# A change to a kernel

A Trainium2 kernel in raw Bass for eight cores. Each change is traced through the code before it is run; then its result is given, and at the end why.

## The inputs

From the reference program:

~~~python
kernel_name = 'mk_decoder_preln_d2_seqx_r4_160f4c'
~~~

The reference program's inputs, by name, type and shape, before any split over the cores:

~~~text
x: float32 [8, 256, 256]
ctx_768: float32 [8, 256, 192]
mask_BxS2_bk0: bool [8, 256]
L0_attn_in_proj_w: float32 [1024, 256]
L0_attn_conv_w: float32 [512, 4]
L0_attn_conv_b: float32 [512]
L0_attn_x_proj_w: float32 [96, 512]
L0_attn_dt_proj_w: float32 [512, 64]
L0_attn_dt_proj_b: float32 [512]
L0_attn_A_log: float32 [512, 16]
L0_attn_D: float32 [512]
L0_attn_conv_w_b: float32 [512, 4]
L0_attn_conv_b_b: float32 [512]
L0_attn_x_proj_w_b: float32 [96, 512]
L0_attn_dt_proj_w_b: float32 [512, 64]
L0_attn_dt_proj_b_b: float32 [512]
L0_attn_A_b_log: float32 [512, 16]
L0_attn_D_b: float32 [512]
L0_attn_out_proj_w: float32 [256, 512]
L0_xattn_ln1_g: float32 [256]
L0_xattn_ln1_b: float32 [256]
L0_xattn_ln2_g: float32 [192]
L0_xattn_ln2_b: float32 [192]
L0_xattn_Wq: float32 [256, 256]
L0_xattn_bq: float32 [256]
L0_xattn_Wk: float32 [192, 256]
L0_xattn_bk: float32 [256]
L0_xattn_Wv: float32 [192, 256]
L0_xattn_bv: float32 [256]
L0_xattn_Wo: float32 [256, 256]
L0_xattn_bo: float32 [256]
L0_ffn_weight: float32 [256, 256]
L1_attn_W_DQ: float32 [256, 32]
L1_attn_b_DQ: float32 [32]
L1_attn_W_UQ: float32 [32, 1024]
L1_attn_b_UQ: float32 [1024]
L1_attn_W_DKV: float32 [256, 32]
L1_attn_b_DKV: float32 [32]
L1_attn_W_UK: float32 [32, 1024]
L1_attn_b_UK: float32 [1024]
L1_attn_W_UV: float32 [32, 1024]
L1_attn_b_UV: float32 [1024]
L1_attn_W_QR: float32 [32, 256]
L1_attn_b_QR: float32 [256]
L1_attn_W_KR: float32 [256, 32]
L1_attn_b_KR: float32 [32]
L1_attn_W_O: float32 [1024, 256]
L1_attn_b_O: float32 [256]
L1_xattn_ln_x_g: float32 [192]
L1_xattn_ln_x_b: float32 [192]
L1_xattn_ln_l_g: float32 [256]
L1_xattn_ln_l_b: float32 [256]
L1_xattn_qn_g: float32 [64]
L1_xattn_kn_g: float32 [64]
L1_xattn_Wq: float32 [256, 256]
L1_xattn_Wkv: float32 [512, 192]
L1_xattn_Wlkv: float32 [512, 256]
L1_xattn_Wo: float32 [256, 256]
L1_xattn_bo: float32 [256]
L1_ffn_U1: float32 [256, 64]
L1_ffn_V1: float32 [64, 1024]
L1_ffn_b1: float32 [1024]
L1_ffn_U2: float32 [1024, 64]
L1_ffn_V2: float32 [64, 256]
L1_ffn_b2: float32 [256]
~~~

## The kernel

This version passes the check below. Parts that the changes do not touch are left out, as marked.

~~~python
from contextlib import ExitStack
import concourse.bass as bass
from concourse import mybir
F32 = mybir.dt.float32
U8 = mybir.dt.uint8
BF16 = mybir.dt.bfloat16
ALU = mybir.AluOpType
ACT = mybir.ActivationFunctionType
AX_X = mybir.AxisListType.X
P = 128
NCORES = 8
SEQ, DM = 256, 256
T = SEQ // P
EPS = 1e-5
BANK = 512
DIN, NSTATE, TAPS, RANK = 512, 16, 4, 64
# ... lines 17 to 24 left out
STEPS = 2 * NSTATE
# ... lines 26 to 30 left out
LAG = 3
D_STEPS = (2, 3, 5, 7)
DC = 192
CK = (P, DC - P)
# ... lines 35 to 56 left out
CONTEXT = (("lcols", (P, NLCOLS)), ("ctx", (P, T, DC)), ("wk0", (P, 2, E0)), ("wv0", (P, 2, E0)), ("wq0", (P, 2, E0)),
           ("wq0t", (P, 2, DM)), ("wo0", (P, 2, DM)), ("wkv1", (P, 2, 2 * DM)), ("out_w", (P, CH, DM)))
# ... lines 59 to 78 left out
def made_before(step, vector):
    return sum(by_vector(k) == vector for k in range(step))
def state_of(step):
    d = step // NSTATE
    place = made_before(step, by_vector(step)) - made_before(d * NSTATE, by_vector(step))
# ... lines 84 to 100 left out
SEMAPHORES = """vv x_in head_in in_x_in in_z_in proj_in_0 proj_in_1 context_in layers_in rows_in mask_in
# ... lines 102 to 106 left out
    decay_ready inject_pool inject_act injected scanned c_mm read_dve read_pool y_summed
    spare_mm spare_saved gate_ready gated gated_turned gated_act gated_dve k1c_mm k1c_saved v1c_saved k1c_turned k1c_t_saved outproj_mm
# ... lines 109 to 116 left out
def decoder_kernel(nc, dram):
    with ExitStack() as stack:
# ... lines 119 to 126 left out
        lcols, ctx_sb, wk0, wv0, wq0, wq0t, wo0, wkv1 = (w[n] for n in "lcols ctx wk0 wv0 wq0 wq0t wo0 wkv1".split())
# ... lines 128 to 137 left out
        ones = sb("ones", [P, P])
# ... lines 139 to 170 left out
        c1_t = sb("c1_t", [P, 2, SEQ])
        context_kv = carve(sb("context_kv", [P, 4 * SEQ]), (("k0_t", (P, 2, SEQ)), ("v0_t", (P, 2, SEQ))))
        after_diag = carve(xc_region, (("gq_t", (P, 2, SEQ)), ("vo", (P, T, DM))))
# ... lines 174 to 176 left out
        k0_t, v0_t, gq_t, vo = context_kv["k0_t"], context_kv["v0_t"], after_diag["gq_t"], after_diag["vo"]
# ... lines 178 to 191 left out
        scales = sb("scales", [P, 4])
# ... lines 193 to 222 left out
        CB, SPARE = BK[6], BK[7]
# ... lines 224 to 252 left out
        SPARE_JOBS = (("du_0", (4,)), ("du_1", (6,)), ("qb", (8,)), ("c_turn", (10,)), ("k0", (12, 12, 13, 14)),
                      ("v0", (16, 16, 17, 18)), ("gq", (20, 20, 21, 22)), ("kb", (24, 24)), ("vo", (26, 26, 27, 28)))
        JOBS = [*(name for name, _ in SPARE_JOBS), "ternary"]
        FILLED = {step: (name, steps) for name, steps in SPARE_JOBS for step in steps}
        EMPTIED = {min(steps[-1] + DBUF, STEPS - 1): name for name, steps in SPARE_JOBS}
        def job(name):
            return JOBS.index(name)
# ... lines 260 to 289 left out
        def _(pool):
            pool.memset(half_c[:, :], -0.5).then_inc(s["consts"], 1)
            pool.memset(ones[:, :], 1.0).then_inc(s["consts"], 1)
# ... lines 293 to 313 left out
            def inject_turned(step):
                d, n = step // NSTATE, state_of(step)
                if step == NSTATE:
                    pool.wait_ge(s["bt_saved"], 2)
                    pool.wait_ge(s["spare_saved"], job("du_1") + 1)
# ... lines 319 to 338 left out
            for step in range(STEPS):
                if step + 2 < STEPS and not by_scalar(step + 2):
# ... lines 341 to 352 left out
            pool.wait_ge(s["scanned"], counted(STEPS - 1))
            pool.tensor_tensor(buv_rep[:, :, :], ones[:, 0:LAT].unsqueeze(1).broadcast_to([P, NH, LAT]),
                               lcols[:, COLS["buv"][0]:COLS["buv"][0] + NH].unsqueeze(2).broadcast_to([P, NH, LAT]), ALU.mult).then_inc(s["w_lat"], 1)
            pool.wait_ge(s["injected"], counted(STEPS - 1))
# ... lines 357 to 359 left out
            pool.wait_ge(s["y_summed"], STEPS + 1)
# ... lines 361 to 375 left out
            pool.wait_ge(s["rows_in"], 16)
            add_bias(0, "bo0")
            pool.wait_ge(s["bias_folded"], 1)
            add_bias(2, "bo")
            for quad in (1, 2):
                pool.wait_ge(s["rinv"], quad + 1)
                for r in range(4):
                    p_row = pexp_of(quad)[:, r * SEQ:(r + 1) * SEQ]
                    pool.tensor_scalar(p_row, p_row, rinv[:, r % 2, 2 * quad + r // 2:2 * quad + r // 2 + 1], 1.0, ALU.mult, ALU.mult).then_inc(s["p_normed_pool"], 1)
            add_bias(3, "bo1")
            for head in range(H1):
                quad = PAIRS + head
                pool.wait_ge(s["rinv"], quad + 1)
                for t in range(T if head < H1 - 1 else 1):
                    p_row = pexp_of(quad)[:, t * 2 * SEQ:(t + 1) * 2 * SEQ]
                    pool.tensor_scalar(p_row, p_row, rinv[:, t, head:head + 1], 1.0, ALU.mult, ALU.mult).then_inc(s["p_normed_pool"], 1)
            inverse_root(4)
            add_bias(4, "b2")
        @block.scalar
        def _(act):
            act.preload_act_table_set("exp_and_others")
            act.wait_ge(s["head_in"], 16)
            act.activation(a_exp[:, :, :], cols[:, :, C_ALOG:NCOLS], ACT.Exp).then_inc(s["a_exped"], 1)
            act.wait_ge(s["m_turned"], 1)
            act.activation(norm_t[:, 0, :], BK[6][:, 0:SEQ], ACT.Copy).then_inc(s["norm_t_saved"], 1)
            act.preload_act_table(ACT.Silu)
            act.wait_ge(s["pads"], 2 * CH + 1)
            def conv_first(d, c):
                at = PAD * 2 if d else 0
                act.activation(xc[d][:, c, :], xpad[c][:, at:at + SEQ], ACT.Identity, bias=cols[:, d, C_CONVB + c:C_CONVB + c + 1],
                               scale=cols[:, d, C_CONVW + TAPS * c:C_CONVW + TAPS * c + 1]).then_inc(s["conv_first"], 1)
            def conv_silu(d, c):
                act.wait_ge(s["conv_sum"], d * CH + c + 1)
                act.activation(xc[d][:, c, :], xc[d][:, c, :], ACT.Silu).then_inc(s["xc_ready"], 1)
            def softplus(d, h):
                act.wait_ge(s["dt_mm"], 2 * d + h + 1)
                act.activation(half(delta[d], h), half(DT[d], h), ACT.Exp).then_inc(s["vv"],1); act.wait_ge(s["vv"],2*d+h+1); act.activation(half(delta[d], h), half(delta[d], h), ACT.Ln, bias=1.0).then_inc(s["delta_ready"], 1)
            for c in range(CH):
                act.wait_ge(s["inproj_mm"], c + 1)
                conv_first(0, c)
                conv_first(1, c)
            for c in range(CH):
                conv_silu(0, c)
            act.wait_ge(s["xproj_mm"], 1)
            act.activation(xdbl[0:XD, 0, :], BK[6][0:XD, 0:SEQ], ACT.Copy).then_inc(s["xdbl_saved"], 1)
            for c in range(CH):
                conv_silu(1, c)
            act.preload_act_table_set("natural_log_exp_and_others")
            for d in range(2):
                for h in range(2):
                    softplus(d, h)
            act.preload_act_table_set("exp_and_others")
            def copy(dst, src, **more):
                return act.activation(dst, src, ACT.Identity if more else ACT.Copy, **more)
            def copy_scaled(dst, src, scale):
                return act.activation(dst, src, ACT.Copy, scale=scale)
            def spare(name):
                act.wait_ge(s["spare_mm"], job(name) + 1)
                if name == "c_turn":
                    for dst, g, b in ((c0_t, "ln2_g", "ln2_b"), (c1_t, "lnx_g", "lnx_b")):
                        for c in range(2):
                            n = CK[c]
                            last = copy(dst[0:n, c, :], SPARE[0:n, c * SEQ:(c + 1) * SEQ], scale=col(g, c, n), bias=col(b, c, n))
                elif name in ("du_0", "du_1"):
                    h = ("du_0", "du_1").index(name)
                    last = copy(du_t[1][:, :, 2 * h * P:(2 * h + 2) * P], SPARE.rearrange("p (t e) -> p t e", t=T))
                elif name in ("k0", "v0"):
                    dst, bias = {"k0": (k0_t, "bk"), "v0": (v0_t, "bv")}[name]
                    for e in range(2):
                        last = copy(dst[:, e, :], SPARE[:, e * SEQ:(e + 1) * SEQ], bias=col(bias, e))
                elif name == "gq":
                    act.wait_ge(s["gq_scaled"], 1)
                    for c in range(2):
                        last = act.activation(gq_t[:, c, :], SPARE[:, c * SEQ:(c + 1) * SEQ], ACT.Copy, scale=g_sc[:, c:c + 1])
                elif name == "qb":
                    for e in range(2):
                        copy(qb[:, e:e + 1], SPARE[:, e:e + 1], bias=col("bq", e))
                    last = copy(bkv_twice[:, :], SPARE[:, 2:3])
                elif name == "kb":
                    last = act.activation(kb_row[:, :], SPARE[0:1, 0:SEQ], ACT.Copy, scale=sc_attn0)
# ... lines 456 to 462 stand in the diff
                if step >= INJ:
                    act.wait_ge(s["injected"], counted(step - INJ))
                if d:
                    act.wait_ge(s["spare_saved"], job("du_1") + 1)
                    act.wait_ge(s["bt_saved"], 2)
                else:
                    act.wait_ge(s["du_t_saved"], 2)
                for t in range(T):
                    last = copy_scaled(inject[:, step % INJ, :].rearrange("p (t e) -> p t e", t=T)[:, t, :], du_t[d][:, t, :], bt[:, d, t, n:n + 1])
                last.then_inc(s["inject_act"], 1)
            act.wait_ge(s["a_ready"], 1)
            for step in range(STEPS):
                d, n = divmod(step, NSTATE)
                if by_scalar(step):
                    inject_turned(step)
                lo, hi = (1, SEQ) if d == 0 else (0, SEQ - 1)
                if step in EMPTIED:
                    spare(EMPTIED[step])
                if step == 9:
                    act.wait_ge(s["c_shifted"], 1)
                    for t in range(T):
                        copy(c_norm[:, t, :], ctx_sb[:, t, :], scale=c_rstd[:, t:t + 1], bias=c_shift[:, t:t + 1]).then_inc(s["c_normed"], 1)
                if n < DBUF:
                    act.wait_ge(s["strip"], DBUF * d + n + 1)
                if step >= DBUF:
                    act.wait_ge(s["scanned"], counted(step - DBUF))
                for c in range(CH):
                    at = c * NSTATE + state_of(step)
                    if n == 0 and c % 2 == 0:
                        act.wait_ge(s["delta_ready"], 2 * d + c // 2 + 1)
                    last = act.activation(chunks(decay[step % DBUF])[:, c, lo:hi], chunks(delta[d])[:, c, lo:hi], ACT.Exp,
                                          scale=a_neg[:, d, at:at + 1])
                    if step == 0 and c % 2:
                        last.then_inc(s["decay_ready"], 1)
                if step:
                    last.then_inc(s["decay_ready"], 1)
            act.preload_act_table(ACT.Silu)
            act.wait_ge(s["z_saved"], 2)
            for h in range(2):
                act.activation(half(gate, h), half(gate, h), ACT.Silu).then_inc(s["gate_ready"], 1)
            act.preload_act_table_set("natural_log_exp_and_others")
            act.wait_ge(s["layers_in"], 16)
            act.activation(tern[:, 0, :], wf.rearrange("p c n -> p (c n)"), ACT.Abs, accum_out=scales[:, 0:1]).then_inc(s["abs_done"], 1)
            spare("ternary")
            act.wait_ge(s["gated_turned"], 1)
            copy(gated[:, 0, :, :].rearrange("p c k -> p (c k)"), half(D[2], 0)).then_inc(s["gated_act"], 1)
            def inverse_root(n, t):
                twice = n in (0, 3)
                act.wait_ge(s["moments"], T * n + t + 1)
                act.activation(var[:, t:t + 1], moments[:, t, 1:2], ACT.Ln, scale=1.0 + EPS if twice else 1.0,
                               bias=eps_c[:, 1:2] if twice else eps_c[:, 0:1]).then_inc(s["var"], 1)
                act.wait_ge(s["var"], T * n + t + 1)
                act.activation(rstd[:, t:t + 1], var[:, t:t + 1], ACT.Exp, scale=-0.5).then_inc(s["rstd"], 1)
            act.wait_ge(s["consts"], 4)
            for t in range(T):
                inverse_root(0, t)
            act.wait_ge(s["k1c_mm"], 1)
            copy(k1c[:, :, :].rearrange("p t d -> p (t d)"), SPARE)
            act.activation(c_sq[:, :], SPARE, ACT.Square).then_inc(s["k1c_saved"], 1)
            def turned(n, g=None, b=None):
                act.wait_ge(s["turned"], T * n + 1)
                if g is None:
                    act.activation(x_t[:, :, 0:P], BK[4][:, 0:2 * P].rearrange("p (c k) -> p c k", c=2), ACT.Copy).then_inc(s["turned_act"], 1)
                else:
                    act.activation(x_t[:, 0, 0:P], BK[4][:, 0:P], ACT.Identity, scale=col(g), bias=col(b))
                    act.activation(x_t[:, 1, 0:P], BK[4][:, P:2 * P], ACT.Identity, scale=col(g, 1), bias=col(b, 1)).then_inc(s["turned_act"], 1)
            def exps(quad, sp, n, keys):
                if quad >= PAIRS:
                    act.wait_ge(s["max_scaled"], quad - PAIRS + 1)
                if 2 <= quad < PAIRS + 2:
                    act.wait_ge(s["p_turned"], quad - 1)
                for r in range(n):
                    if quad < PAIRS:
                        act.wait_ge(s["neg_ready"], quad + 1)
                    c, h = (r % 2, 2 * quad + r // 2) if quad < PAIRS else (r, quad - PAIRS)
                    scale = 1.0 if quad < PAIRS else q_rms[:, c, h:h + 1]
                    act.activation(pexp_of(quad)[:, r * keys:(r + 1) * keys], sp[:, r * keys:(r + 1) * keys], ACT.Exp, scale=scale,
                                   bias=negm_of(quad)[:, r:r + 1], accum_out=rsum[:, c, h:h + 1]).then_inc(s["pexp"], 1)
            def heads_out(products, bank):
                act.wait_ge(s["pv_mm"], products)
# ... lines 543 to 551 left out
            act.wait_ge(s["k1c_mm"], 2)
            copy(v1[:, 0:2, :].rearrange("p t d -> p (t d)"), BK[4]).then_inc(s["v1c_saved"], 1)
# ... lines 554 to 556 left out
            copy(k1_t[:, :, 0:SEQ], SPARE.rearrange("p (c k) -> p c k", c=2)).then_inc(s["k1c_t_saved"], 1)
# ... lines 558 to 630 left out
        def _(pe):
            def rows_times(dst, src_t, weight, lo=0, n=DM, kp=(P, P)):
                for t in range(T):
                    for c in range(2):
                        last = pe.matmul(dst[:, t * n:(t + 1) * n], src_t[0:kp[c], c, t * P:(t + 1) * P], weight[0:kp[c], c, lo:lo + n],
                                         start=c == 0, stop=c == 1)
                return last
            def cols_times(dst, weight, src_t, kp=(P, P)):
                for e in range(2):
                    for c in range(2):
                        last = pe.matmul(dst[:, e * SEQ:(e + 1) * SEQ], weight[0:kp[c], c, e * P:(e + 1) * P], src_t[0:kp[c], c, :],
                                         start=c == 0, stop=c == 1)
                return last
            spin = ones[:, :].bitcast(BF16)
# ... lines 645 to 652 left out
                        last = pe.transpose(banks[c][0:n, at + t * P:at + (t + 1) * P], src[:, t, c * P:c * P + n], ident[:, :])
                return last
            pe.wait_ge(s["consts"], 2)
            keep_warm(22, BK[6])
            pe.wait_ge(s["head_in"], 16)
            for c in range(2):
                for t in range(T):
                    pe.wait_ge(s["m_normed"], t + 1)
                    last = pe.transpose(BK[6 + c][:, t * P:(t + 1) * P], m_norm[:, t, c * P:(c + 1) * P], ident[:, :])
                last.then_inc(s["m_turned"], 1)
            pe.wait_ge(s["in_x_in"], 16)
            pe.wait_ge(s["norm_t_saved"], 2)
            pe.wait_ge(s["pads"], 2 * CH + 1)
            for m in range(CH):
                if m == 2:
                    pe.wait_ge(s["conv_first"], 2)
                for c in range(2):
                    last = pe.matmul(xpad[m][:, PAD:PAD + SEQ], in_x[:, c, m * P:(m + 1) * P], norm_t[:, c, :], start=c == 0, stop=c == 1)
                last.then_inc(s["inproj_mm"], 1)
            for sums, n in ((1, 6), (2, 6), (3, 6)):
                pe.wait_ge(s["conv_sum"], sums)
                keep_warm(n, BK[6])
            def x_proj(d):
                if d:
                    pe.wait_ge(s["xdbl_saved"], d)
                for c in range(CH):
                    pe.wait_ge(s["xc_ready"], d * CH + c + 1)
                    last = pe.matmul(BK[6][0:XD, 0:SEQ], xp_w[:, d, c, :], xc[d][:, c, :], start=c == 0, stop=c == CH - 1)
                last.then_inc(s["xproj_mm"], 1)
            def dt_proj(dst, d, c):
                return pe.matmul(dst, dt_w[0:ONES_ROW + 1, d, c * P:(c + 1) * P], xdbl[0:ONES_ROW + 1, d, :], start=True, stop=True)
            def b_turned(d):
                pe.wait_ge(s["xdbl_saved"], d + 1)
                if d:
                    pe.wait_ge(s["bt_saved"], d)
                for t in range(T):
                    at = (d * T + t) * 2 * NSTATE
                    last = pe.transpose(SPARE[:, at:at + 2 * NSTATE], xdbl[RANK:RANK + 2 * NSTATE, d, t * P:(t + 1) * P],
                                        ident[RANK:RANK + 2 * NSTATE, RANK:RANK + 2 * NSTATE])
                last.then_inc(s["bt_mm"], 1)
            def dt_products(d):
                for h in range(2):
                    for c in range(2 * h, 2 * h + 2):
                        last = dt_proj(DT[d][:, c * SEQ:(c + 1) * SEQ], d, c)
                    last.then_inc(s["dt_mm"], 1)
            pe.wait_ge(s["proj_in_0"], 32)
            x_proj(0)
            pe.wait_ge(s["xdbl_saved"], 1)
            dt_products(0)
            b_turned(0)
            for sums in (5, 7):
                pe.wait_ge(s["conv_sum"], sums)
                keep_warm(4, BK[6])
            pe.wait_ge(s["proj_in_1"], 32)
            x_proj(1)
            pe.wait_ge(s["xdbl_saved"], 2)
            pe.wait_ge(s["conv_sum"], 2 * CH)
            dt_products(1)
            def spare_begins(name):
                k = job(name)
                if k:
                    pe.wait_ge(s["spare_saved"], k)
                if name == "qb":
                    pe.wait_ge(s["context_in"], 16)
                elif name == "c_turn":
                    pe.wait_ge(s["c_normed"], T)
                elif name in ("du_0", "du_1"):
                    pe.wait_ge(s["du_ready"], 2 + ("du_0", "du_1").index(name) + 1)
                elif name == "ternary":
                    pe.wait_ge(s["abs_done"], 1)
            def spare_whole(name):
                spare_begins(name)
                if name == "c_turn":
                    last = turn_rows((SPARE, SPARE), c_norm, DC)
                elif name in ("du_0", "du_1"):
                    last = du_turn(1, ("du_0", "du_1").index(name), SPARE)
                elif name == "qb":
                    for e in range(2):
                        for c in range(2):
                            pe.matmul(SPARE[:, e:e + 1], wq0[:, c, e * P:(e + 1) * P], col("ln1_b", c), start=c == 0, stop=c == 1)
# ... lines 733 to 739 stand in the diff
                dst = SPARE[:, a * SEQ:(a + 1) * SEQ]
                if name in ("k0", "v0"):
                    weight = {"k0": wk0, "v0": wv0}[name]
                    return pe.matmul(dst, weight[0:CK[c], c, a * P:(a + 1) * P], c0_t[0:CK[c], c, :], start=c == 0, stop=c == 1)
                if name == "gq":
                    return pe.matmul(dst, wq0t[:, c, a * P:(a + 1) * P], k0_t[:, c, :], start=c == 0, stop=c == 1)
                if name == "kb":
                    return pe.matmul(SPARE[0:1, 0:SEQ], qb[:, i:i + 1], k0_t[:, i, :], start=i == 0, stop=i == 1)
                return pe.matmul(dst, v0_t[:, c, a * P:(a + 1) * P], wo0[:, c, :], start=c == 0, stop=c == 1)
            def spare_with(step):
                name, steps = FILLED[step]
                if len(steps) == 1:
                    spare_whole(name)
                    return
                if step == steps[0]:
                    spare_begins(name)
                for i in range(len(steps)):
                    if steps[i] == step:
                        last = spare_product(name, i)
                if step == steps[-1]:
                    last.then_inc(s["spare_mm"], 1)
            def c_row(step):
                k = made_before(step, True)
                if k:
                    pe.wait_ge(s["read_dve"], k)
                at = RANK + NSTATE + state_of(step)
                pe.matmul(CB[:, 0:SEQ], ident[RANK:RANK + 2 * NSTATE, at:at + 1].broadcast_to([2 * NSTATE, P]),
                          xdbl[RANK:RANK + 2 * NSTATE, step // NSTATE, :], start=True, stop=True).then_inc(s["c_mm"], 1)
            def du_turn(d, h, bank):
                for t in range(T):
                    for i in range(2):
                        last = pe.transpose(bank[:, t * 2 * P + i * P:t * 2 * P + (i + 1) * P], chunks(du[d])[:, 2 * h + i, t * P:(t + 1) * P], ident[:, :])
                return last
            def injected(step, lo, hi):
                for c in range(lo, hi):
                    for t in range(T):
                        last = pe.transpose(INJECT[step % 2][:, c * SEQ + t * P:c * SEQ + (t + 1) * P],
                                            inject[:, step % INJ, t * DIN + c * P:t * DIN + (c + 1) * P], ident[:, :])
                last.then_inc(s["injected"], 1)
            def inject_step(step):
                if by_scalar(step):
                    pe.wait_ge(s["inject_act"], injected_by(step, True))
                else:
                    pe.wait_ge(s["inject_pool"], injected_by(step, False))
                if step == 1:
                    pe.wait_ge(s["delta_ready"], 4)
                else:
                    pe.wait_ge(s["scanned"], counted(step - 2))
                injected(step, 0, CH)
            def summed(step, t):
                for c in range(CH):
                    last = pe.matmul(half(Y, t)[:, c * P:(c + 1) * P], chunks(readout[:, step % RO, :])[:, c, t * P:(t + 1) * P], ident[:, :],
                                     start=False, stop=step == STEPS - 1, is_transpose=True, skip_group_check=True)
                return last
            def sum_step(step):
                if by_vector(step):
                    pe.wait_ge(s["read_dve"], made_before(step + 1, True))
                else:
                    pe.wait_ge(s["read_pool"], made_before(step + 1, False))
                for t in range(T):
                    last = summed(step, t)
                last.then_inc(s["y_summed"], 1)
            def z_product(t, c):
                last = pe.matmul(half(Y, t), norm_t[:, c, t * P:(t + 1) * P], in_z[:, c, :], start=c == 0, stop=c == 1)
                if c == 1:
                    last.then_inc(s["z_mm"], 1)
            pe.wait_ge(s["in_z_in"], 16)
            for h in range(2):
                pe.wait_ge(s["du_ready"], h + 1)
                du_turn(0, h, half(D[1], h)).then_inc(s["du_turned"], 1)
                if h == 0:
                    z_product(0, 0)
            z_product(0, 1)
            b_turned(1)
            for h in range(2):
                pe.wait_ge(s["inject_pool"], h + 1)
                pe.wait_ge(s["du_t_saved"], 2)
                injected(0, 2 * h, 2 * h + 2)
                z_product(1, h)
            def y_begins():
                pe.wait_ge(s["z_saved"], 2)
                for t in range(T):
                    pe.matmul(half(Y, t), spin[:, 0::2], spin.unsqueeze(1).broadcast_to([P, 2, SEQ]), start=True, stop=False, skip_group_check=True)
            def x_times_d(c):
                for t in range(T):
                    for d in range(2):
                        pe.matmul(half(Y, t)[:, c * P:(c + 1) * P], xc[d][:, c, t * P:(t + 1) * P], d_diag[:, d, c, :], start=False, stop=False, skip_group_check=True)
            for step in range(STEPS):
                if step + 1 < STEPS:
                    inject_step(step + 1)
                if by_vector(step):
                    c_row(step)
                if step == 2:
                    y_begins()
                    pe.wait_ge(s["diag_ready"], 2)
                if step >= LAG:
                    sum_step(step - LAG)
                if step in D_STEPS:
# ... lines 838 to 845 stand in the diff
            spare_whole("ternary")
            for t in range(T):
                pe.wait_ge(s["gated"], t + 1)
                for c in range(CH):
                    last = pe.transpose(half(D[2], t)[:, c * P:(c + 1) * P], gated_t[:, t * DIN + c * P:t * DIN + (c + 1) * P], ident[:, :])
                last.then_inc(s["gated_turned"], 1)
            for t in range(T):
                if t == 0:
                    pe.wait_ge(s["gated_act"], 1)
                else:
                    pe.wait_ge(s["gated_dve"], 1)
                for c in range(CH):
                    last = pe.matmul(BK[2 + t][:, 0:DM], gated[:, t, c, :], out_w[:, c, :], start=c == 0, stop=c == CH - 1)
                last.then_inc(s["outproj_mm"], 1)
            def turn(n):
                for t in range(T):
                    pe.wait_ge(s["normed"], T * n + t + 1)
                    for c in range(2):
                        last = pe.transpose(BK[4 + t][:, c * P:(c + 1) * P], nrm[:, t, c * P:(c + 1) * P], ident[:, :])
                    last.then_inc(s["turned"], 1)
            def tile_turned(n, t):
                if t == 0:
# ... lines 868 to 875 stand in the diff
            for t in range(T):
                tile_turned(0, t)
                for c in range(2):
                    last = pe.matmul(BK[t][:, 0:SEQ], x_t[:, c, t * P:(t + 1) * P], gq_t[:, c, :], start=False, stop=c == 1,
                                     skip_group_check=True)
                last.then_inc(s["score0"], 1)
            def context_values(t):
                for c in range(2):
                    last = pe.matmul(BK[4][:, t * DM:(t + 1) * DM], c1_t[0:CK[c], c, t * P:(t + 1) * P], wkv1[0:CK[c], c, DM:2 * DM],
                                     start=c == 0, stop=c == 1)
                return last
            context_values(0)
            pe.wait_ge(s["k1c_saved"], 1)
            for c in range(T):
                pe.wait_ge(s["exp0"], c + 1)
                for k in range(2):
                    last = pe.transpose(BK[6 + k][:, c * P:(c + 1) * P],
                                        pe_[:, 0, c * SEQ + k * P:c * SEQ + (k + 1) * P], ident[:, :])
            last.then_inc(s["p0_turned"], 1)
            keep_warm(5, BK[2])
            pe.wait_ge(s["p0_act"], 1)
            pe.wait_ge(s["p0_dve"], 1)
            p0 = p_t[:, 0, 0:2 * SEQ].rearrange("p (k q) -> p k q", k=2)
            for t in range(T):
                for k in range(2):
                    last = pe.matmul(BK[2 + t][:, 0:DM], p0[:, k, t * P:(t + 1) * P], vo[:, k, :], start=k == 0, stop=k == 1)
                last.then_inc(s["out0_mm"], 1)
            context_values(1).then_inc(s["k1c_mm"], 1)
            pe.wait_ge(s["k1c_normed"], 1)
            turn_rows((SPARE, SPARE), k1c).then_inc(s["k1c_turned"], 1)
            pe.wait_ge(s["x_added"], 2 * T)
            for h in range(NH):
                at = h * (LAT + 1)
                last = pe.matmul(BK[2][QROW:QROW + LAT + 1, at:at + LAT + 1], uq_t[:, h, :], uk_t[:, h, :], start=True, stop=True)
            last.then_inc(s["fold_mm"], 1)
            pe.wait_ge(s["v1c_saved"], 1)
            turn(1)
            keep_warm(2, BK[3])
            pe.wait_ge(s["tern_ready"], 1)
            for t in range(T):
                tile_turned(1, t)
                for c in range(2):
                    last = pe.matmul(BK[t][:, 0:DM], x_t[:, c, t * P:(t + 1) * P], wf[:, c, :], start=c == 0, stop=c == 1)
                last.then_inc(s["ffn0_mm"], 1)
            for h in range(NH):
                at = h % 4 * LAT
                last = pe.matmul(BK[6][at:at + LAT, h // 4 * DM:(h // 4 + 1) * DM], uv_t[:, h, :], w_o[:, h, :], start=True, stop=True)
            last.then_inc(s["fold_mm"], 1)
            pe.wait_ge(s["w_lat"], 4)
            pe.wait_ge(s["k1c_t_saved"], 1)
            for h in range(NH):
                at = h % 4 * LAT
                last = pe.matmul(BK[7][at:at + LAT, 0:DM], buv_rep[:, h, :], w_o[:, h, :], start=h < 4, stop=h >= 4)
            last.then_inc(s["fold_mm"], 1)
            turn(2)
            keep_warm(3, BK[2])
            pe.wait_ge(s["x_added"], 3 * T)
            for t in range(T):
                tile_turned(2, t)
                for c in range(2):
                    last = pe.matmul(BK[3][QROW:QROW + LAT, t * P:(t + 1) * P], w_dq[:, c, :], x_t[:, c, t * P:(t + 1) * P], start=c == 0, stop=c == 1)
            last.then_inc(s["cq_mm"], 1)
            for t in range(T):
                for c in range(2):
                    last = pe.matmul(BK[1][:, t * P:(t + 1) * P], w_lat[:, c, :], x_t[:, c, t * P:(t + 1) * P], start=c == 0, stop=c == 1)
            last.then_inc(s["lat_mm"], 1)
            def head(q):
                if q >= 2:
                    pe.wait_ge(s["head_saved"], q - 1)
                pe.matmul(half(D[3], q % 2)[:, 0:SEQ], fold_pairs[:, 2 * q:2 * q + 2, :].rearrange("p h n -> p (h n)"), cq[:, :], start=True, stop=True).then_inc(s["head_mm"], 1)
            def score(q):
                if q >= 2:
                    pe.wait_ge(s["pexp"], 4 * (q - 1))
                pe.wait_ge(s["head_saved"], q + 1)
                for c in range(T):
                    for hh in range(2):
                        at, lo = (hh * 2 + c) * SEQ, hh * QROW
                        last = pe.matmul(D[q % 2][:, at:at + SEQ], qh[lo:lo + QROW, q, c * P:(c + 1) * P], kk[lo:lo + QROW, :], start=True, stop=True)
                        if c == T - 1:
                            last.then_inc(s["scored"], 1)
# ... lines 956 to 1010 left out
            pe.matmul(BK[3][:, DM:2 * DM], ones[:, :], bias_parts[:, :], start=True, stop=True).then_inc(s["fold_mm"], 1)
# ... lines 1012 to 1124 left out
        def _(dve):
# ... lines 1126 to 1167 left out
            def bt_saved(d):
                dve.wait_ge(s["bt_mm"], d + 1)
                dve.tensor_copy(bt[:, d, :, :].rearrange("p t n -> p (t n)"), SPARE[:, d * T * 2 * NSTATE:(d + 1) * T * 2 * NSTATE]).then_inc(s["bt_saved"], 1)
# ... lines 1171 to 1189 left out
            def scan(step):
# ... lines 1191 to 1198 left out
                if step >= HBUF:
                    before = step - HBUF
                    if by_vector(before):
                        dve.wait_ge(s["read_dve"], made_before(before + 1, True))
                    else:
                        dve.wait_ge(s["read_pool"], made_before(before + 1, False))
                scan_part(step, 0, W)
            def read_out(step):
                dve.wait_ge(s["scanned"], counted(step))
                dve.wait_ge(s["c_mm"], made_before(step + 1, True))
                if step >= RO:
                    dve.wait_ge(s["y_summed"], step - RO + 1)
                dve.tensor_tensor(chunks(readout[:, step % RO, :]), chunks(state[step % HBUF]),
                                  CB[:, 0:SEQ].unsqueeze(1).broadcast_to([P, CH, SEQ]), ALU.mult).then_inc(s["read_dve"], 1)
            for step in range(STEPS):
# ... lines 1214 to 1234 left out
            dve.wait_ge(s["scanned"], counted(STEPS - 1))
            dve.wait_ge(s["c_mm"], made_before(STEPS, True))
            dve.wait_ge(s["y_summed"], STEPS - RO)
            for t in range(T):
                k = STEPS - 1
                dve.tensor_tensor(chunks(readout[:, k % RO, :])[:, :, t * P:(t + 1) * P], chunks(state[k % HBUF])[:, :, t * P:(t + 1) * P],
                                  CB[:, t * P:(t + 1) * P].unsqueeze(1).broadcast_to([P, CH, P]), ALU.mult).then_inc(s["read_dve"], 1)
            dve.wait_ge(s["gate_ready"], 2)
            for t in range(T):
                dve.wait_ge(s["y_summed"], STEPS + t)
# ... lines 1245 to 1292 left out
            dve.wait_ge(s["spare_saved"], job("ternary") + 1)
            dve.tensor_scalar(scales[:, 1:2], scales[:, 1:2], 1.0 / (DM * DM), EPS, ALU.mult, ALU.max).then_inc(s["scale_step"], 1)
            dve.wait_ge(s["scale_step"], 1)
            dve.tensor_scalar(scales[:, 2:3], scales[:, 1:2], 0.5, None, ALU.mult).then_inc(s["scale_step"], 1)
            dve.tensor_scalar(scales[:, 3:4], scales[:, 1:2], -0.5, None, ALU.mult).then_inc(s["scale_step"], 1)
# ... lines 1298 to 1302 left out
            dve.tensor_scalar(tern[:, 1, :], flat, scales[:, 2:3], scales[:, 1:2], ALU.is_gt, ALU.mult).then_inc(s["tern_step"], 1)
            dve.tensor_scalar(tern[:, 2, :], flat, scales[:, 3:4], scales[:, 1:2], ALU.is_lt, ALU.mult).then_inc(s["tern_step"], 1)
# ... lines 1305 to 1439 left out
def layout(a):
# ... lines 1441 to 1468 left out
    parts = {
# ... lines 1470 to 1475 left out
        "wo0": two(f[x0 + "Wo"]), "wkv1": two(below(f[x1 + "Wkv"].T, 2 * P)), "out_w": two(f[m + "out_proj_w"].T),
# ... lines 1477 to 1513 left out
~~~

## The check

Each version is built for the chip and then run in the instruction-level simulator with its race detector on. The run must end, and the outputs must be finite and agree with the reference within bounds. A version can fail by a data race, a semaphore race, a deadlock, NaN or inf, wrong values, a read of memory that it has not written, or a refusal by the build. The simulator fills memory that was never written with NaN and refuses most reads of bytes that still belong to an earlier tile.

## Change 1, to the kernel above

~~~diff
--- before.py
+++ after.py
@@ -456,7 +456,7 @@
                 elif name == "vo":
                     last = copy(vo[:, :, :].rearrange("p t d -> p (t d)"), SPARE)
                 elif name == "ternary":
-                    last = copy(scales[:, 1:2], SPARE[:, 0:1])
+                    last = copy(scales[:, 1:2], CB[:, 0:1])
                 last.then_inc(s["spare_saved"], 1)
             def inject_turned(step):
                 d, n = step // NSTATE, state_of(step)
@@ -733,7 +733,7 @@
                     for hh in range(2):
                         last = pe.matmul(SPARE[hh * QROW:(hh + 1) * QROW, 2:3], ident[:, 0:QROW], col("bkv"), start=True, stop=True)
                 elif name == "ternary":
-                    last = pe.matmul(SPARE[:, 0:1], ones[:, :], scales[:, 0:1], start=True, stop=True)
+                    last = pe.matmul(CB[:, 0:1], ones[:, :], scales[:, 0:1], start=True, stop=True)
                 last.then_inc(s["spare_mm"], 1)
             def spare_product(name, i):
                 a, c = divmod(i, 2)
@@ -838,8 +838,14 @@
                     x_times_d(D_STEPS.index(step))
                 if step in FILLED:
                     spare_with(step)
-            for step in range(STEPS - LAG, STEPS - 1):
-                sum_step(step)
+            def context_keys(t):
+                for c in range(2):
+                    last = pe.matmul(SPARE[:, t * DM:(t + 1) * DM], c1_t[0:CK[c], c, t * P:(t + 1) * P], wkv1[0:CK[c], c, 0:DM], start=c == 0, stop=c == 1)
+                return last
+            sum_step(STEPS - 3)
+            pe.wait_ge(s["spare_saved"], job("vo") + 1)
+            context_keys(0)
+            sum_step(STEPS - 2)
             for t in range(T):
                 pe.wait_ge(s["read_dve"], made_before(STEPS, True) + t)
                 summed(STEPS - 1, t).then_inc(s["y_summed"], 1)
@@ -868,8 +874,7 @@
                     pe.wait_ge(s["turned_act"], n + 1)
                 else:
                     pe.wait_ge(s["turned_dve"], n + 1)
-            pe.wait_ge(s["spare_saved"], len(JOBS))
-            rows_times(SPARE, c1_t, wkv1, kp=CK).then_inc(s["k1c_mm"], 1)
+            context_keys(1).then_inc(s["k1c_mm"], 1)
             turn(0)
             for t in range(T):
                 pe.matmul(BK[t][:, 0:SEQ], ones[0:1, :], kb_row[:, :], start=True, stop=False, skip_group_check=True)
~~~

### Trace

1. The diff, hunk by hunk.
 - ACT `spare("ternary")`: source `SPARE[:, 0:1]` (BK[7]) becomes `CB[:, 0:1]` (BK[6]). Destination `scales[:, 1:2]` stays.
 - PE `spare_whole("ternary")`: destination becomes `CB[:, 0:1]`. Operands `ones` and `scales[:, 0:1]` stay.
 - PE tail of the step loop: `range(STEPS - LAG, STEPS - 1)` becomes explicit `sum_step(STEPS - 3)` and `sum_step(STEPS - 2)`. Between them stand a wait on `spare_saved` and `context_keys(0)`, writing SPARE columns 0:256.
 - PE after out-projection: the wait `spare_saved >= len(JOBS)` and `rows_times(SPARE, ...)` go; `context_keys(1)` writes SPARE columns 256:512 and increments `k1c_mm`.

2. Constants. STEPS = 32, LAG = 3. The old range gave 29 and 30; the new calls give 29 and 30. JOBS holds nine spare names (du_0, du_1, qb, c_turn, k0, v0, gq, kb, vo) and "ternary": job("vo") = 8, job("ternary") = 9, len = 10. The new wait is `spare_saved >= 9`, the one that `spare_begins("ternary")` also makes. The sum sequence, and so the values of `y_summed`, are unchanged: sum_step(29) gives 30, sum_step(30) gives 31, and the two halves of step 31 give 32 and 33.

3. Does the ternary product overwrite a C row still being read in CB? The last row is written by `c_row` of the last vector step, and DVE reads CB in the final pair, t = 0 and 1, each with `.then_inc(s["read_dve"], 1)`. Let V = made_before(32, True). The code after the loop treats step 31 as a vector step: earlier read-outs bring `read_dve` to V-1, t = 0 to V, t = 1 to V+1. PE waits `made_before(STEPS, True) + t`, that is V, then V+1, before `spare_whole("ternary")`. Both reads have completed when PE passes the second wait. GpSimd cannot touch PSUM, so it is no reader of CB. The write is ordered after the last printed reader.

4. Can a PE write hit CB before or while ACT takes the scalar out? ACT waits `spare_mm >= 10`; that increment rides on the ternary matmul itself, so the data is there. After it PE writes half(D[2], t), BK[2], BK[3], SPARE, then BK[4 + t] in turn(0), BK[t] scores, and BK[4] values. The first later printed write to BK[6] is `pe.transpose(BK[6 + k]...)` under `exp0`. The old wait for `spare_saved >= 10` is gone, so something else must close this. PE waits `gated_act >= 1` before the out-projection; ACT issues that copy after `spare("ternary")`. The Trainium skill (PSUM page) calls the ScalarE queue strict FIFO. Further, PE waits `k1c_saved >= 1` directly before those transposes, still later on ACT. DVE also waits `spare_saved >= 10` itself before it uses `scales[:, 1:2]`. The removed wait is covered for CB.

5. What else did the removed wait guard? Its other purpose was to keep `rows_times` from overwriting column 0 of SPARE before ACT read the ternary sum. That sum has left SPARE, so the reader is gone. The remaining reader of SPARE before the keys is the copy for "vo".

6. context_keys(0) against "vo". `vo` is filled at 26, 26, 27, 28, with `spare_mm` reaching 9 at step 28. ACT empties it at min(28 + DBUF, 31), copying SPARE and making `spare_saved` 9. PE waits for 9 before the first new matmul. No ACT read and PE write of BK[7] meet here.

7. Can that new wait, placed before sum_step(30), close a cycle? ACT reaches the vo job at step 31 at the latest. If it is a scalar step, ACT first needs `injected` for step 31-INJ, which PE has issued by loop trip 30. Before that, decay of earlier steps needs `scanned` of steps at most 30-DBUF. DVE scans wait for read-outs HBUF steps back; read-outs wait `y_summed >= step - RO + 1`. At the new wait PE has delivered `y_summed` = 30 and every injection. A read-out would need 31 only for step 30 + RO, with RO at least 1 that is step 31 or later, and its scan lies beyond what ACT needs at or before step 31. DVE's final block waits `STEPS - RO`, at most 31, given by sum_step(30), which waits on nothing after that block. The values of DBUF and RO and the body of the DVE step loop are left out, but no printed edge runs back from ACT's step 31 to sum_step(30). It stays open only as a small risk.

8. Are the operands of context_keys(0) written? `c1_t` comes from ACT in "c_turn", before `spare_saved` = 4, so 9 covers both chunks: rows 0:128 and 0:64 by `n = CK[c]`. The matmul reads `c1_t[0:CK[c], c, ...]`, the same rows. `wkv1` stands in the CONTEXT list with `wq0` and `wk0`; PE passed `context_in >= 16` in "qb" at step 8, in the same stream, which the earlier version also relied on for it. Its load line is left out. Width 0:DM is columns 0:256, as `rows_times` took with lo=0, n=DM. Output 256 fp32 = 1 KiB of one bank.

9. Do the has_written bits survive splitting the two halves? context_keys(0) does c = 0 with start, c = 1 without. PE runs them back to back into the bank, so the second adds. context_keys(1) at c = 0 with start clears the bits for all of BK[7] but not the data; the first half is finished, and its group adds nothing more. The ternary `start=True`, which would have struck SPARE column 0 and its data, is in BK[6], where the C row has been consumed. Y's open accumulation lies in other banks, because SPARE and CB were active while Y accumulated throughout the loop.

10. Does anything write or read BK[7] between keys(0) and keys(1)? Printed PE work there: sums into Y, ternary into BK[6], transposes into D[2], products into BK[2] and BK[3]. `half(D[2], 0)` is a pair bank; scores use D[0], D[1] for the first four banks, the heads D[3], and `turned` BK[4]. The definition of D is left out, yet this use points to D[2] = banks 4 and 5. On ACT, between "vo" and the wait for `k1c_mm` no read of SPARE remains. DVE's lines 1245 to 1292 are not shown.

11. The handoff. ACT waits `k1c_mm >= 1`, then copies all 512 columns of SPARE. The increment is on the last matmul of keys(1); by the Trainium skill (TensorE page) matmuls complete in program order, so keys(0) has landed. `k1c_mm` still gets one increment here and the second from `context_values(1)`. ACT's wait for 1 precedes any reuse of the bank, since PE's transposes into BK[7] wait for `k1c_saved`.

12. Names: `context_keys` is defined in the PE body before both calls, and `SPARE`, `CB`, `CK` are in the enclosing scope. fp32 `ones` by a [P, 1] operand is unchanged.

13. Weighing. No certain fault found. The riskiest new access is the ternary write to `CB[:, 0:1]` over the last C row; `pe.wait_ge(s["read_dve"], made_before(STEPS, True) + t)` at t = 1 closes it. Next is the early key product over "vo", closed by `pe.wait_ge(s["spare_saved"], job("vo") + 1)`. What is left is a cycle or reader in unseen lines. The forecast is that it passes.

Verdict before the run: it passes the check (chance of passing: 91 in 100).

### Result

The version passed the check.

## Why change 1 passed

A near version deadlocked:

~~~text
DeadlockException: Deadlock detected!
simulate(): machine quiescent with 18 timeline(s) still parked — deadlock:
  core 0 I-1633: parked on SemWait { wait: SyncWait { sync_type: semaphore, id: 153, ant_name: Some("read_dve"), wait_mode: sem_ge_imm, wait_value: Some(10), wait_reg: None }, receive_overhead_ns: 12 }
  core 0 I-2373: parked on SemWait { wait: SyncWait { sync_type: semaphore, id: 160, ant_name: Some("gated_turned"), wait_mode: sem_ge_imm, wait_value: Some(2), wait_reg: None }, receive_overhead_ns: 7 }
[cut]
~~~

From that version to this one:

~~~diff
--- before.py
+++ after.py
@@ -850,5 +850,4 @@
                 pe.wait_ge(s["read_dve"], made_before(STEPS, True) + t)
                 summed(STEPS - 1, t).then_inc(s["y_summed"], 1)
-            pe.wait_ge(s["read_dve"], made_before(STEPS, True) + T)
             spare_whole("ternary")
             for t in range(T):
~~~

The change moves the ternary sum into `CB[:, 0:1]`, where DVE's last C row is still being multiplied. `made_before(STEPS, True)`, call it V, counts every vector step. The last block increments `read_dve` twice, once per half, so with step 31 a vector step the count ends at V + 1. The loop `pe.wait_ge(s["read_dve"], made_before(STEPS, True) + t)` waits V at t = 0 and V + 1 at t = 1. The second wait stands before `spare_whole("ternary")`, so both reads of CB have completed when PE overwrites it.

The near version adds one more wait, `made_before(STEPS, True) + T`, with T = 256 // 128 = 2. The message has a wait parked on `read_dve` at 10, so V is 8 and the count stops at 9. PE stays there and never issues the gated transposes, which fits the other parked wait, `gated_turned` at 2. That parking is likely downstream of the first. The rule comes from the code: a wait may ask only for increments that are issued, and here that limit is V + 1. The added wait protects nothing that the t = 1 wait does not. The simulator's pass is no run on a chip.

The trace in hindsight. The forecast was right, and step 3 decided it: it counted `read_dve` from V-1 to V and V+1 and placed both waits ahead of the ternary write. The message agrees: a wait for 10 = V + 2 gives V = 8, so the highest value is 9. Step 3 took step 31 as a vector step, since `by_vector` is left out; the parked value supports that. Step 7 rested on unseen values of DBUF and RO and an unseen DVE loop; the pass settles that no cycle forms in the simulator. Steps 9 and 10 placed Y and D[2] without their definitions, and step 10 lacked DVE lines; the pass shows no reported conflict there.

To carry over. When a PSUM result is moved into a bank that another engine is still reading, and a wait on that reader's semaphore is all that orders the new write after the reads, count that reader's increments to the last read, and check that the wait asks for exactly that total: less leaves a read open, more never ends if nothing raises the semaphore again.
